# A change to a kernel

A Trainium2 kernel in raw Bass. Each change is traced through the code before it is run; then its result is given, and at the end why.

## The inputs

From the reference program:

~~~python
kernel_name = 'mk_flamingo_gated_d1_seqx_r8_3f3221'
~~~

The reference program's inputs, by name, type and shape:

~~~text
x: float32 [8, 256, 256]
ctx_2048: float32 [8, 1601, 256]
g_xattn: float32 [1]
g_ffn: float32 [1]
L0_xattn_ln_w: float32 [256]
L0_xattn_ln_b: float32 [256]
L0_xattn_wq: float32 [2048, 256]
L0_xattn_wq_scale: float32 []
L0_xattn_q_in_scale: float32 [256]
L0_xattn_wqx: float32 [2048, 256]
L0_xattn_wqx_scale: float32 []
L0_xattn_qx_in_scale: float32 [256]
L0_xattn_wk: float32 [1024, 256]
L0_xattn_wk_scale: float32 []
L0_xattn_k_in_scale: float32 [256]
L0_xattn_wv: float32 [1024, 256]
L0_xattn_wv_scale: float32 []
L0_xattn_v_in_scale: float32 [256]
L0_xattn_w_kv_x: float32 [2048, 256]
L0_xattn_qln_w: float32 [128]
L0_xattn_qln_b: float32 [128]
L0_xattn_kln_w: float32 [128]
L0_xattn_kln_b: float32 [128]
L0_xattn_qxln_w: float32 [128]
L0_xattn_qxln_b: float32 [128]
L0_xattn_kxln_w: float32 [128]
L0_xattn_kxln_b: float32 [128]
L0_xattn_wproj: float32 [256, 4096]
L0_xattn_proj_w_scale: float32 []
L0_xattn_proj_in_scale: float32 []
L0_xattn_proj_smooth: float32 [4096]
L0_ffn_router_w: float32 [8, 256]
L0_ffn_gate_up_proj: float32 [8, 256, 1024]
L0_ffn_down_proj: float32 [8, 512, 256]
L0_ffn_shared_gate_w: float32 [256, 512]
L0_ffn_shared_up_w: float32 [256, 512]
L0_ffn_shared_down_w: float32 [512, 256]
~~~

## The kernel

This version passes the check below. Parts that the changes do not touch are left out, as marked.

~~~python
from contextlib import ExitStack
import concourse.bass as bass
from concourse import mybir
ALU = mybir.AluOpType
ACT = mybir.ActivationFunctionType
AX_X = mybir.AxisListType.X
AX_XY = mybir.AxisListType.XY
F32 = mybir.dt.float32
F16 = mybir.dt.float16
BF16 = mybir.dt.bfloat16
U16 = mybir.dt.uint16
I32 = mybir.dt.int32
P = 128
B, S, H = 8, 256, 256
SC = 1601
G, HPG, D = 8, 2, 128
CK = H // P
ST = S // P
CT = (SC + P - 1) // P
LAST = SC - (CT - 1) * P
NT = ST + CT
Q = HPG * S
GW = 2 * HPG * D + 2 * D
QW = HPG * D + 2 * HPG
EW = QW + D
RW = 2 * EW
VW = D + 1
LEVER = 64.0
SLICES = (0, D, EW, EW + D, QW)
TURNED = (0, 1, 4, 2, 3)
SCALE = float(D) ** -0.5
EPS = 1e-5
FP8_MAX = 448.0
E, I = 8, 512
FC = I // P
U = E + 1
WU = CK * 2 * I + FC * H
PIECES = B * G
PIECE = U * WU // PIECES
# ... lines 40 to 51 stand in the diff
CTX_W = SC - 6 * P
KV_TILES = [(2 * j, 2) for j in range(CT // 2)] + [(CT - 1, 1)]
KT_TILES = [(0, 6), (6, 7)]
MX_W = 417
MX_STARTS = [0, 6 * P - MX_W, 6 * P, SC - MX_W]
# ... lines 57 to 75 stand in the diff
    def __init__(self, half, const):
        self.half, self.const = half, const
    def slot(self):
        return self.const % 2
    def released_before(self):
        return self.half + self.const // 2
    def ready(self):
        return self.half * 2 + (self.const + 1)
    def back(self, n):
        return Jobs(self.half, self.const - n)
    def step(self):
        self.const += 1
def plan(engine, fori):
    every = PREP_JOBS + 1
    engine.body(-1, G - 2, Jobs(0, 0), attend=False, prep=False, phase_a=True, ot=False)
    at = 2 + len(PROJECT_JOBS)
    engine.body(-1, G - 1, Jobs(0, at), attend=False, ot=False)
    at += PREP_JOBS
    engine.body(0, 0, Jobs(0, at), ot=False)
    at += PREP_JOBS
    def rest(b, last):
        half = b * (ROW_JOBS // 2)
        n = at
# ... lines 99 to 105 stand in the diff
        engine.body(b + 1, 0, Jobs(half, n), pj=True)
    half, n = rest(B - 1, True)
    engine.tail(B - 1, Jobs(half, n))
NEWTON = 3
RSQRT_STEPS = 1 + 3 * NEWTON
def rsqrt(nc, out, v, t, wait):
    yield wait(nc.vector.tensor_scalar(out.bitcast(I32), v.bitcast(I32), -0.5, float(0x5F3759DF), ALU.mult, ALU.add))
    for _ in range(NEWTON):
        yield wait(nc.vector.tensor_tensor(t, out, out, ALU.mult))
        yield wait(nc.vector.scalar_tensor_tensor(out=t, in0=t, scalar=-0.5, in1=v, op0=ALU.mult, op1=ALU.mult))
        yield wait(nc.vector.scalar_tensor_tensor(out=out, in0=t, scalar=1.5, in1=out, op0=ALU.add, op1=ALU.mult))
MOMENT_STEPS = 4 + RSQRT_STEPS
def moments(nc, stats, n, mean, rstd, tmp, eps, wait):
    me, mo, ve, vo = (stats[:, :, i] for i in (1, 4, 2, 5))
    nc.vector.tensor_tensor(tmp[0], me, mo, ALU.add)
    nc.vector.tensor_tensor(tmp[1], me, mo, ALU.subtract)
    yield wait(nc.vector.tensor_tensor(tmp[2], ve, vo, ALU.add))
    nc.vector.tensor_scalar(mean, tmp[0], 0.5, None, ALU.mult)
    yield wait(nc.vector.scalar_tensor_tensor(out=tmp[3], in0=tmp[1], scalar=0.25, in1=tmp[1], op0=ALU.mult, op1=ALU.mult))
    yield wait(nc.vector.scalar_tensor_tensor(out=tmp[3], in0=tmp[2], scalar=1.0 / n, in1=tmp[3], op0=ALU.mult, op1=ALU.add))
    yield wait(nc.vector.tensor_tensor(tmp[3], tmp[3], eps, ALU.add))
    yield from rsqrt(nc, rstd, tmp[3], tmp[2], wait)
def attention_block(nc, a, x1_dram, inv_smooth, slots, w_split):
    with ExitStack() as ctx:
        def sb(name, shape, dt):
            return ctx.enter_context(nc.sbuf_tensor(name, shape, dt))
        def sem(name):
            return ctx.enter_context(nc.semaphore(name))
        ident32 = sb("ident32", [P, P], F32)
        ident16 = sb("ident16", [P, P], F16)
        identb = sb("identb", [P, P], BF16)
        w_self = sb("w_self", [P, CK, G * 2 * EW], F16)
        wkv_hi = sb("wkv_hi", [P, CK, G * 2 * D], F16)
        wkv_lo = sb("wkv_lo", [P, CK, G * 2 * D], F16)
        w_proj = sb("w_proj", [P, 4 * G, H], F16)
        cols = sb("cols", [P, 32], F32)
        inv_scale = sb("inv_scale", [P, 4, H], F32)
# ... lines 143 to 184 left out
        with nc.sbuf_tensor("w_stage", [P, 4, WC], F32) as w_stage, \
# ... lines 186 to 194 left out
            pieces = [n for n, x in enumerate(loads) if isinstance(x[1], tuple)]
# ... lines 196 to 326 left out
        q_mag = sb("q_mag", [P, 1024], BF16)
# ... lines 328 to 370 left out
        ctx_split = sem("ctx_split")
        vself_hi_done = sem("vself_hi_done")
        kv_evac = sem("kv_evac")
        stat_step = sem("stat_step")
        self_norm = [sem("self_norm0"), sem("self_norm1")]
        norm_bias_done = sem("norm_bias_done")
        k_norm = sem("k_norm")
        selfT_hi_done = sem("selfT_hi_done")
        kxT_hi_done = sem("kxT_hi_done")
        keyed_step = sem("keyed_step")
        keyed_done = sem("keyed_done")
        mx_done = sem("mx_done")
        mx_step = sem("mx_step")
        scores_done = sem("scores_done")
        exp_done = sem("exp_done")
        plo_dve = sem("plo_dve")
        plo_pool = sem("plo_pool")
        p_free = sem("p_free")
        o_done = sem("o_done")
        o_recip = sem("o_recip")
        o_free = sem("o_free")
        q_step = sem("q_step")
        rq_step = sem("rq_step")
        ro_mag = sem("ro_mag")
        ro_sum = sem("ro_sum")
        ro_done = sem("ro_done")
        rq_mag = sem("rq_mag")
        rq_sum = sem("rq_sum")
        rq_done = sem("rq_done")
        init_done = sem("init_done")
        blank = v_lo[:, 1].rearrange("p t n -> p (t n)").bitcast(F32)[:, 0:H]
        slots_cleared = sem("slots_cleared")
        piece_loaded = sem("piece_loaded")
        piece_hi_done = sem("piece_hi_done")
        piece_lo_done = sem("piece_lo_done")
        piece_stored = sem("piece_stored")
# ... lines 407 to 413 stand in the diff
            return slot_free[jobs.slot()], jobs.released_before() + 1
        class Body:
            def index(self, b, g):
                self.b, self.g = b, g
                self.at = b * G + g
                self.pr, self.pq = self.at + 1, self.at + 2
                self.ap, self.pp = g % 2, 1 - g % 2
                self.pair = b * (G // 2) + g // 2
                self.row = b + 1 if g >= G - 2 else b
            def kv_home(self, j):
                return (self.pr, self.pp) if j == len(KV_TILES) - 1 else (self.pq, self.ap)
            def early(self):
                return isinstance(self.at, int) and self.at < 0
        class PE(Body):
            def __init__(self, pe):
                self.pe, self.seen = pe, {}
            def start(self, jobs):
                if not (isinstance(jobs.half, int) and jobs.released_before() == 0):
                    self.pe.wait_ge(slot_free[jobs.slot()], jobs.released_before())
                return work[:, jobs.slot(), :]
            def job(self, name, jobs):
                pe, w = self.pe, self.start(jobs)
                j = int(name[2:]) if name[2:] else 0
                kind, pp = name[:2], self.pp
                if kind == "XA":
                    pe.wait_ge(rq_done, (self.b + 1) * ST + ST)
                    wb = w[:, 0:512].bitcast(BF16).rearrange("p (n s) -> p n s", s=S)
                    for st in range(ST):
                        for n in range(4):
                            o = slice((j * 4 + n) * P, (j * 4 + n + 1) * P)
                            last = nc.tensor.transpose(wb[:, n, st * P:(st + 1) * P], rq[:, st, o], identb[:])
                elif kind == "SP":
                    if j == 0 and self.g == G - 2:
                        pe.wait_ge(*self.seen["XA1"])
                    for to, n, t, at in ((0, QW, 0, 0), (QW, D, 1, QW), (512, QW, 3, EW), (512 + QW, D, 2, EW + QW)):
                        for i in range(2 * CK):
# ... lines 450 to 490 left out
                elif kind in ("NS", "NC"):
                    context = int(kind == "NC")
# ... lines 493 to 496 left out
                elif kind == "OT":
                    pe.wait_ge(ro_done, self.ot)
# ... lines 499 to 510 left out
            def scores(self, k, ahead=0):
# ... lines 512 to 516 left out
                if k == 0:
                    pe.wait_ge(*self.seen["ST1"])
                    pe.wait_ge(*self.seen["NS0"])
                if k == ST:
                    pe.wait_ge(*released(self.nc_job))
                pe.wait_ge(exp_done, tile + 1)
                q = slice(0, 2) if k < ST else slice(3, 5)
                q_hi = selfT_hi[:, ap, q, :].rearrange("p h s -> p (h s)")
                q_lo = selfT_lo[:, ap, q, :].rearrange("p h s -> p (h s)")
                if k < ST:
                    k_hi, k_lo = (x[:, ap, 2, k * P:(k + 1) * P] for x in (selfT_hi, selfT_lo))
                else:
                    k_hi, k_lo = (x[:, ap, t * P:t * P + r] for x in (kxT_hi, kxT_lo))
                o = score[0:r, (ap + k) % 2, :]
                nc.tensor.matmul(o, k_hi, q_hi, start=True, stop=False)
                nc.tensor.matmul(o, k_hi, q_lo, start=False, stop=False)
                nc.tensor.matmul(o, k_lo, q_hi, start=False, stop=True).then_inc(scores_done, 1)
            def pv(self, k):
                pe, ap, a_ = self.pe, self.ap, self.at
                t = k - ST
                r = P if k < ST else rows_of(t)
                if k == 0:
                    pe.wait_ge(o_free, a_ * 2 + 1)
                if k == ST:
                    pe.wait_ge(o_free, a_ * 2 + 2)
                if k % 2 == 0:
                    pe.wait_ge(plo_dve, a_ * DVE_LO + (k // 2 + 1))
                else:
                    pe.wait_ge(plo_pool, a_ * POOL_LO + (k // 2 + 1))
                first, final = k in (0, ST), k in (ST - 1, NT - 1)
                for j in range(4):
                    o = o_ps[:, j // 3, (j % 3) * VW:(j % 3) * VW + VW]
                    ph = p_hi[0:r, k % RING, j * P:(j + 1) * P]
                    pl = p_lo[0:r, k % RING, j * P:(j + 1) * P]
                    nc.tensor.matmul(o, ph, v_hi[0:r, ap, k, :], start=first and j in (0, 3), stop=False, skip_group_check=True)
                    nc.tensor.matmul(o[:, 0:D], ph, v_lo[0:r, ap, k, :], start=False, stop=False, skip_group_check=True)
                    last = nc.tensor.matmul(o, pl, v_hi[0:r, ap, k, :], start=False, stop=final, skip_group_check=True)
                last.then_inc(p_free, 1)
# ... lines 555 to 562 stand in the diff
                    if prep and k + LEAD >= NT:
                        self.scores(k + LEAD - NT, 1)
                    for name in names:
                        self.job(name, jobs)
                    if attend:
                        self.pv(k)
            def tail(self, b, jobs):
                self.ot = b * G + G
                for name in ("OT", "PJ0", "PJ1"):
                    self.job(name, jobs)
        class ACTE(Body):
            def __init__(self, act):
                self.act = act
            def job(self, name, jobs):
                act, w, pp = self.act, work[:, jobs.slot(), :], self.pp
                j = int(name[2:]) if name[2:] else 0
                kind = name[:2]
                vp = self.kv_home(j)[1] if kind == "KV" else self.ap
                free = slot_free[jobs.slot()]
                if kind not in ("MX", "MS", "PJ"):
                    act.wait_ge(work_ready, jobs.ready())
                if kind == "XA":
                    wb = w[:, 0:512].bitcast(BF16).rearrange("p (n s) -> p n s", s=S)
                    for i in range(4):
                        n = j * 4 + i
                        last = nc.scalar.activation(xq_hi[:, n // CK, n % CK, :], wb[:, i, :], ACT.Copy, scale=col("in_scale", n))
                    last.then_inc(xq_hi_done, 1)
                elif kind == "SP":
                    nc.scalar.activation(raw_self[:, j, :].rearrange("p (s n) -> p s n", n=EW),
                                         w.rearrange("p (s n) -> p s n", n=512)[:, :, 0:EW], ACT.Copy)
                    nc.scalar.activation(v_hi[:, vp, j, 0:D], w[:, 512 + QW:512 + EW], ACT.Copy, scale=col("wv_s"))\
                        .then_inc(vself_hi_done, 1)
                elif kind == "KV":
                    t0, n = KV_TILES[j]
                    r = rows_of(t0)
                    o = w[0:r, 0:n * 2 * D].rearrange("p (t n) -> p t n", n=2 * D)
                    nc.scalar.activation(raw_k[0:r, t0:t0 + n, :], o[:, :, 0:D], ACT.Copy)
                    nc.scalar.activation(v_hi[0:r, vp, ST + t0:ST + t0 + n, 0:D], o[:, :, D:2 * D], ACT.Copy).then_inc(kv_evac, 1)
                elif kind == "ST":
                    tokens = slice(j * P, (j + 1) * P)
                    for o, n, by in ((0, 2, 0), (3, 2, 1)):
                        nc.scalar.activation(selfT_hi[:, pp, o:o + n, tokens],
                                             w[:, o * P:(o + n) * P].rearrange("p (h s) -> p h s", s=P),
                                             ACT.Identity, bias=shift[:, by:by + 1])
                    nc.scalar.activation(selfT_hi[:, pp, 2, tokens], w[:, 2 * P:3 * P], ACT.Copy).then_inc(selfT_hi_done, 1)
                elif kind == "KT":
                    c0 = KT_TILES[j][0] * P
                    n = min(SC - c0, KT_TILES[j][1] * P)
                    nc.scalar.activation(kxT_hi[:, pp, c0:c0 + n], w[:, 0:n], ACT.Copy).then_inc(kxT_hi_done, 1)
                elif kind in ("NS", "NC"):
                    at = 3 if kind == "NC" else 0
                    nc.scalar.activation(selfT_lo[0:1, pp, at:at + HPG, :].rearrange("p h s -> p (h s)"), w[0:1, 0:Q], ACT.Copy,
                                         scale=1.0 / LEVER).then_inc(free, 1)
                elif kind == "OT":
                    self.out_turned(w, free)
                jobs.step()
            def scale_self(self, n0, n1):
                self.act.wait_ge(norm_bias_done, self.pq * ST + ((n1 - 1) // 5 + 1))
                for n in range(n0, n1):
                    st, i = divmod(n, 5)
                    o = raw_self[:, st, SLICES[i] + 1:SLICES[i] + D]
                    src = bent[:, st, i, 1:D] if i < 4 else o
                    last = nc.scalar.activation(o, src, ACT.Identity, bias=norm_bias[:, st, i:i + 1], scale=rstd[:, n:n + 1])
                    if i == 4:
                        last.then_inc(self_norm[st], 1)
            def split_ctx(self, part):
                n = (self.b + 1) * len(CTX_PARTS) + part
                c0, c1 = CTX_PARTS[part]
                self.act.wait_ge(ctx_loaded, n * 16 + 16)
                nc.scalar.activation(ctx_hi[:, :, c0:c1], ctx_in[:, :, 0:c1 - c0], ACT.Copy).then_inc(ctx_hi_done, 1)
            def out_turned(self, w, free):
                g = self.cat_g
                nc.scalar.activation(catT[:, bass.ds(g * 4, 4), :].rearrange("p c s -> p (c s)"), w.bitcast(BF16)[:, 0:1024],
                                     ACT.Copy).then_inc(free, 1)
            def exp(self, k, ahead=0):
                act, a_ = self.act, (self.pr if ahead else self.at)
                ap = self.pp if ahead else self.ap
                r = P if k < ST else rows_of(k - ST)
                tile = a_ * NT + k
                act.wait_ge(scores_done, tile + 1)
                act.wait_ge(p_free, tile + 1)
                s = score[0:r, (ap + k) % 2, :]
                nc.scalar.activation(p_f[0:r, k % RING, :], s, ACT.Exp, scale=SCALE)
                nc.scalar.activation(p_hi[0:r, k % RING, :], s, ACT.Exp, scale=SCALE).then_inc(exp_done, 1)
# ... lines 647 to 653 stand in the diff
                for k, names in enumerate(steps):
                    if attend and k + 1 < NT:
                        self.exp(k + 1)
                    if prep and k + 1 == NT:
                        self.exp(0, 1)
                    for name in names:
                        self.job(name, jobs)
                    if attend and k == PIECE_HI_STEP:
                        self.act.wait_ge(piece_loaded, self.at * 16 + 16)
                        if not (isinstance(self.at, int) and self.at == 0):
                            self.act.wait_ge(piece_stored, self.at * 32)
                        nc.scalar.activation(piece_hi[:], piece[:], ACT.Copy).then_inc(piece_hi_done, 1)
                    if proj and k in SCALE_STEPS:
                        self.scale_self(*SCALE_STEPS[k])
                    if attend and proj and g in CTX_STEPS and k == CTX_STEPS[g][1] and (phase_a or g == G - 2):
                        self.split_ctx(CTX_STEPS[g][0])
            def tail(self, b, jobs):
                self.cat_g = G - 1
                self.job("OT", jobs)
# ... lines 673 to 682 stand in the diff
                self.dve = dve
            def magnitudes(self, y, wait):
                wait(nc.vector.tensor_scalar(y, y, FP8_MAX, -FP8_MAX, ALU.min, ALU.max))
                wait(nc.vector.tensor_scalar(q_mag[:].bitcast(U16), y.bitcast(U16), 0x7F80, 0x0040,
                                             ALU.bitwise_and, ALU.bitwise_or))
                return nc.vector.tensor_scalar(q_mag[:], q_mag[:], 1.5 * 2.0 ** -6, 2.0 ** 20, ALU.max, ALU.mult)
            def norm_tokens(self):
                dve, base = self.dve, (self.b + 1) * X_STEPS
                dve.wait_ge(x_loaded, (self.b + 1) * 16 + 16)
                n = [0]
                def wait(ins):
                    n[0] += 1
                    ins.then_inc(x_step, 1)
                    dve.wait_ge(x_step, base + n[0])
                for rnd in range(2):
                    for st in range(ST):
                        last = nc.vector.bn_stats(x_stats[:, st, :], xt[:, st, :])
                    wait(last)
                    for i, _ in enumerate(moments(nc, x_stats[:], H, x_mean[:], x_rstd[:], [x_tmp[:, i] for i in range(4)],
                                                  eps_x[:], wait)):
                        if i % 5 == 4:
                            yield
                    for st in range(ST):
                        last = nc.vector.tensor_scalar(xt[:, st, :], xt[:, st, :], x_mean[:, st:st + 1], x_rstd[:, st:st + 1],
                                                       ALU.subtract, ALU.mult)
                    wait(last)
                    yield
                wait(nc.vector.tensor_tensor(xt[:], xt[:], lnw_bc[:].unsqueeze(1).to_broadcast([P, ST, H]), ALU.mult))
                yield
                wait(nc.vector.tensor_tensor(xt[:], xt[:], lnb_bc[:].unsqueeze(1).to_broadcast([P, ST, H]), ALU.add))
                for st in range(ST):
                    yield
                    wait(nc.vector.tensor_tensor(rq[:, st, :].rearrange("p (t n) -> p t n", t=4),
                                                 xt[:, st, :].unsqueeze(1).to_broadcast([P, 4, H]), inv_scale[:], ALU.mult))
                assert n[0] == X_STEPS
            def token_magnitudes(self, st):
                dve, base, n = self.dve, (self.b + 1) * (2 * ST) + 2 * st, [0]
                if not (isinstance(self.b, int) and self.b < 0 and st == 0):
                    dve.wait_ge(rq_done, (self.b + 1) * ST + st)
# ... lines 722 to 728 left out
            def job(self, name, jobs):
# ... lines 730 to 790 left out
                elif kind == "PJ":
                    dve.wait_ge(work_ready, jobs.ready())
                    if j == 0:
                        dve.wait_ge(xres_loaded, self.pj * 16 + 16)
# ... lines 795 to 836 left out
                nc.vector.tensor_scalar(mx_neg[:, 4:8], mx[:, 0, 4:8], -1.0, None, ALU.mult).then_inc(mx_step, 1)
            def low(self, k, ahead=0):
                r = P if k < ST else rows_of(k - ST)
                self.dve.wait_ge(exp_done, (self.pr if ahead else self.at) * NT + (k + 1 + EXP_CREDIT))
                nc.vector.tensor_tensor(p_lo[0:r, k % RING, :], p_f[0:r, k % RING, :], p_hi[0:r, k % RING, :], ALU.subtract)\
                    .then_inc(plo_dve, 1)
            def take_outputs(self, src, g):
                dve, a_ = self.dve, self.at
                dve.wait_ge(p_free, a_ * NT + (RING + (ST if src == 0 else NT)))
                if src == 0:
                    dve.wait_ge(smooth_loaded[self.ap], self.pair * 16 + 16)
                nc.vector.reciprocal(o_rinv[:, src, 0:3], o_ps[:, 0, D:3 * VW:VW])
                nc.vector.reciprocal(o_rinv[:, src, 3:4], o_ps[:, 1, D:D + 1]).then_inc(o_recip, 1)
                dve.wait_ge(o_recip, a_ * 2 + (src + 1))
                for j in range(4):
                    last = nc.vector.scalar_tensor_tensor(
                        out=yo[:, (src * 4 + j) * P:(src * 4 + j + 1) * P], in0=o_ps[:, j // 3, (j % 3) * VW:(j % 3) * VW + D],
                        scalar=o_rinv[:, src, j:j + 1], in1=smooth[:, self.ap, (src * 2 + j // 2) * D:(src * 2 + j // 2 + 1) * D],
                        op0=ALU.mult, op1=ALU.mult)
                last.then_inc(o_free, 1)
            def round_outputs(self, a_):
                dve, base, n = self.dve, a_ * Q_STEPS, [0]
                dve.wait_ge(o_free, a_ * 2 + 3)
                def wait(ins):
                    n[0] += 1
                    ins.then_inc(q_step, 1)
                    dve.wait_ge(q_step, base + n[0])
                self.magnitudes(yo[:], wait).then_inc(ro_mag, 1)
                assert n[0] == Q_STEPS
            def split_ctx(self, part):
                c0, c1 = CTX_PARTS[part]
                self.dve.wait_ge(ctx_hi_done, (self.b + 1) * len(CTX_PARTS) + (part + 1))
                nc.vector.tensor_tensor(ctx_lo[:, :, c0:c1], ctx_in[:, :, 0:c1 - c0], ctx_hi[:, :, c0:c1], ALU.subtract)\
                    .then_inc(ctx_split, 1)
            def body(self, b, g, jobs, attend=True, prep=True, proj=True, ot=True, phase_a=False, pj=False):
                self.index(b, g)
                self.pj = b - 1
# ... lines 874 to 880 stand in the diff
                    for st in range(ST):
                        self.token_magnitudes(st)
                    for part in range(len(CTX_PARTS)):
                        self.split_ctx(part)
                for k, names in enumerate(steps):
                    if k == 0 and attend and ot:
                        self.round_outputs(self.at - 1)
                    if attend and k % 2 == 1:
                        self.low(k + 1)
                    if prep and k + 1 == NT:
                        self.low(0, 1)
                    if attend and k == ST:
# ... lines 893 to 903 stand in the diff
                                break
                    if attend and k >= 5:
                        next(tokens, None)
                    if attend and phase_a and k in MAG_STEPS:
                        self.token_magnitudes(MAG_STEPS.index(k))
                    if attend and proj and g in CTX_STEPS and k == CTX_STEPS[g][2] and (phase_a or g == G - 2):
                        self.split_ctx(CTX_STEPS[g][0])
                if attend:
                    assert next(tokens, None) is None
                    self.take_outputs(1, g)
                if first:
                    self.dve.wait_ge(slots_cleared, 16)
            def tail(self, b, jobs):
                self.pj = b
                self.round_outputs(b * G + (G - 1))
# ... lines 919 to 926 stand in the diff
            def round_sum(self, y, n, ready, done):
                self.pool.wait_ge(ready, n + 1)
                nc.gpsimd.tensor_tensor(q_sum[:], y, q_mag[:], ALU.add).then_inc(done, 1)
            def round_difference(self, dst, n, summed, done):
                self.pool.wait_ge(summed, n + 1)
                nc.gpsimd.tensor_tensor(dst, q_sum[:], q_mag[:], ALU.subtract).then_inc(done, 1)
            def key_terms(self):
                base, n = self.pq * 3, [0]
                def wait(ins):
                    n[0] += 1
                    ins.then_inc(keyed_step, 1)
                    self.pool.wait_ge(keyed_step, base + n[0])
                parts = raw_self[:].rearrange("p t (s n) -> p t s n", n=EW)
                centre, spread = (x[:, 0:10].rearrange("p (t i) -> p t i", i=5)[:, :, 0:4] for x in (mean, rstd))
                term, part = keyed[:, 0], keyed[:, 1]
                by_src = [x.rearrange("p t (s h) -> p t s h", h=HPG) for x in (term, part)]
                over = [ST, 2, HPG]
                nc.gpsimd.tensor_tensor(by_src[0], parts[:, :, :, HPG * D:HPG * D + HPG], parts[:, :, :, HPG * D + HPG:QW], ALU.add)
                nc.gpsimd.memset(raw_self[:, :, QW:QW + 1], LEVER)
                wait(nc.gpsimd.tensor_tensor(by_src[1], centre.rearrange("p t (s h) -> p t s h", h=HPG),
                                             key_mean[:].unsqueeze(1).unsqueeze(3).to_broadcast([P] + over), ALU.mult))
                wait(nc.gpsimd.tensor_tensor(term, term, part, ALU.subtract))
                wait(nc.gpsimd.tensor_tensor(term, term, spread, ALU.mult))
                nc.gpsimd.tensor_tensor(parts[:, :, :, 0:HPG * D:D], by_src[0],
                                        key_bias[:].unsqueeze(1).unsqueeze(3).to_broadcast([P] + over), ALU.add).then_inc(keyed_done, 1)
            def scale_keys(self, half):
                t0, n = KT_TILES[half]
                o = raw_k[:, t0:t0 + n, 1:D]
                nc.gpsimd.tensor_tensor(o, o, rstd[:, 10 + t0:10 + t0 + n].unsqueeze(2).to_broadcast([P, n, D - 1]), ALU.mult)
                nc.gpsimd.memset(raw_k[:, t0:t0 + n, 0:1], LEVER).then_inc(k_norm, 1)
            def round_tokens(self, st, step):
                n = (self.b + 1) * ST + st
                if step == 0:
                    self.round_sum(rq[:, st, :], n, rq_mag, rq_sum)
                else:
                    self.round_difference(rq[:, st, :], n, rq_sum, rq_done)
# ... lines 963 to 969 stand in the diff
                for k, names in enumerate(steps):
                    if attend and k % 2 == 0 and k + 1 < NT:
                        m = k + 1
                        r = P if m < ST else rows_of(m - ST)
                        pool.wait_ge(exp_done, self.at * NT + (m + 1 + EXP_CREDIT))
                        nc.gpsimd.tensor_tensor(p_lo[0:r, m % RING, :], p_f[0:r, m % RING, :], p_hi[0:r, m % RING, :],
                                                ALU.subtract).then_inc(plo_pool, 1)
                    if prep and k == LATE_NORM_STEP:
                        pool.wait_ge(stat_step, self.pr * STAT_STEPS + STAT_STEPS)
                        self.scale_keys(1)
                    if proj and k == KEY_STEP:
                        pool.wait_ge(stat_step, self.pq * STAT_STEPS + STAT_STEPS // 2)
                        self.key_terms()
# ... lines 983 to 989 stand in the diff
                        nc.gpsimd.tensor_tensor(piece_lo[:], piece[:], piece_hi[:], ALU.subtract).then_inc(piece_lo_done, 1)
                    if attend and phase_a and k in ROUND_STEPS:
                        for n in ROUND_STEPS[k]:
                            self.round_tokens(n // 2, n % 2)
                    for name in names:
                        jobs.step()
            def tail(self, b, jobs):
                n = b * G + (G - 1)
                self.round_sum(yo[:], n, ro_mag, ro_sum)
                self.round_difference(ro[:], n, ro_sum, ro_done)
        class SP(Body):
            def __init__(self, sp):
                self.sp = sp
            def load_ctx(self, row, part):
                c0, c1 = CTX_PARTS[part]
                self.sp.dma_start(ctx_in[:, :, 0:c1 - c0], a["ctxT"][bass.ds(row, 1), :, c0:c1].rearrange("a (c p) n -> p (a c) n", p=P))\
                    .then_inc(ctx_loaded, 16)
            def store_piece(self, n):
                self.sp.wait_ge(piece_lo_done, n + 1)
                for i, x in enumerate((piece_hi, piece_lo)):
                    self.sp.dma_start(w_split[bass.ds(n, 1), i].rearrange("a p n -> p (a n)"), x[:]).then_inc(piece_stored, 16)
            def load_piece(self, n):
                self.sp.dma_start(piece[:], a["w_experts"][bass.ds(n, 1)].rearrange("a p n -> p (a n)")).then_inc(piece_loaded, 16)
            def load_tokens(self, row, to, done):
                self.sp.dma_start(to[:], a["x"][bass.ds(row, 1)].rearrange("a (t p) n -> p (a t) n", p=P)).then_inc(done, 16)
            def body(self, b, g, jobs, attend=True, prep=True, proj=True, ot=True, phase_a=False, pj=False):
                sp = self.sp
                self.index(b, g)
                if phase_a and not attend:
                    sp.wait_ge(init_done, 2)
                    self.load_tokens(0, xt, x_loaded)
                    self.load_ctx(0, 0)
                    sp.wait_ge(ctx_split, 1)
                    self.load_ctx(0, 1)
                if g == 1 and not (isinstance(b, int) and b == B - 1):
                    sp.wait_ge(x_step, (b + 1) * X_STEPS)
                    self.load_tokens(b + 1, xt, x_loaded)
                    sp.wait_ge(ctx_split, (b + 1) * len(CTX_PARTS))
                    self.load_ctx(b + 1, 0)
                if attend and proj and g == G - 2:
                    sp.wait_ge(ctx_split, (b + 1) * len(CTX_PARTS) + 1)
                    self.load_ctx(b + 1, 1)
                if prep:
                    gp = (g + 1) % G
                    if attend:
                        sp.wait_ge(o_free, self.at * 2 + 1)
                    sp.dma_start(smooth[:, self.pp, :], inv_smooth[bass.ds(gp, 1), :].partition_broadcast(P).rearrange("p a n -> p (a n)"))\
                        .then_inc(smooth_loaded[self.pp], 16)
                if attend:
                    if not (isinstance(self.at, int) and self.at == 0):
# ... lines 1040 to 1046 stand in the diff
                sp.wait_ge(x1_stored, row * 16 + 16)
                self.load_tokens(row, x_res, xres_loaded)
                sp.wait_ge(*released(pj1))
                sp.dma_start(x1_dram[bass.ds(row, 1)].rearrange("a (t p) n -> p (a t) n", p=P), x_res[:]).then_inc(x1_stored, 16)
            def tail(self, b, jobs):
                self.store_piece(PIECES - 1)
                self.residual(b, Jobs(jobs.half, jobs.const + 2))
        with nc.Block() as block:
            @block.sync
            def _(sp):
                sp.wait_ge(p_free, RING)
                sp.dma_start(slots.rearrange("(j p) n -> p j n", p=P), blank.unsqueeze(1).to_broadcast([P, NB, H]))\
                    .then_inc(slots_cleared, 16)
                plan(SP(sp), sp.Fori)
                sp.wait_ge(x1_stored, 16 * B + 16)
                sp.wait_ge(slots_cleared, 16)
                sp.wait_ge(piece_stored, PIECES * 32)
            @block.tensor
            def _(pe):
                pe.wait_ge(init_done, 2)
                plan(PE(pe), pe.Fori)
            @block.scalar
            def _(act):
                act.wait_ge(init_done, 2)
                plan(ACTE(act), act.Fori)
            @block.vector
            def _(dve):
                nc.vector.memset(v_hi[:], 1.0).then_inc(exp_done, EXP_CREDIT)
                nc.vector.memset(v_lo[:], 0.0).then_inc(p_free, RING)
                nc.vector.memset(stats[:], 0.0).then_inc(init_done, 1)
                nc.vector.memset(eps_x[:], EPS).then_inc(o_free, 1)
                nc.vector.memset(x_mean[:], 0.0).then_inc(x1_stored, 16)
                nc.vector.memset(raw_k[:], 0.0).then_inc(init_done, 1)
                dve.wait_ge(init_done, 2)
                plan(DVE(dve), dve.Fori)
            @block.gpsimd
            def _(pool):
                plan(Pool(pool), pool.Fori)
TG = 4
NG = B * ST // TG
TOK = TG * P
TT = B * ST
NB = TT + E - 1
SHARED_FIRST = 3
STEPS = [("shared", r, c) for r in range(SHARED_FIRST) for c in range(FC)] + [("block", j, 0) for j in range(NB)]\
    + [("shared", r, c) for r in range(SHARED_FIRST, NG) for c in range(FC)]
NS = len(STEPS)
def experts_block(nc, a, x1, x_slots, y_slots, w_split, out):
    with ExitStack() as ctx:
# ... lines 1096 to 1100 left out
        before = sb("e_before", [P, P], BF16)
# ... lines 1102 to 1194 left out
        shared_before = [sum(1 for kind, _, _ in STEPS[:s] if kind == "shared") for s in range(NS + 1)]
# ... lines 1196 to 1200 left out
        with nc.Block() as block:
# ... lines 1202 to 1237 left out
            def _(pe):
# ... lines 1239 to 1351 left out
                for s in range(NS):
# ... lines 1353 to 1363 left out
                    if ahead < NS:
# ... lines 1365 to 1374 left out
            def _(act):
# ... lines 1376 to 1406 left out
                for s in range(NS):
# ... lines 1408 to 1417 left out
                    if kind == "block" and s + 1 < NS:
                        gate_silu(s + 1)
                    hidden_hi(s)
                    if ahead < NS and STEPS[ahead][0] == "block" and STEPS[ahead][1] == 0:
                        block_hi(0)
                    if ahead < NS and STEPS[ahead][0] == "block" and STEPS[ahead][1] + 1 < NB:
# ... lines 1424 to 1429 left out
            def _(dve):
# ... lines 1431 to 1526 left out
                for s in range(NS):
# ... lines 1528 to 1543 left out
                    if STEPS[s][0] == "block":
                        if s + 1 < NS:
# ... lines 1546 to 1548 left out
                    if ahead < NS and STEPS[ahead][0] == "block" and STEPS[ahead][1] == 0:
                        block_lo(0)
                    if ahead < NS and STEPS[ahead][0] == "block" and STEPS[ahead][1] + 1 < NB:
# ... lines 1552 to 1554 left out
                take_group(NG - 1, NS - 1)
            @block.gpsimd
            def _(pool):
# ... lines 1558 to 1577 left out
                for s in range(NS):
# ... lines 1579 to 1586 left out
                    if s == NS - FC:
# ... lines 1588 to 1593 left out
def program(nc, a, out):
    inv_smooth = nc.dram_tensor("inv_smooth", (G, 4 * D), F32, kind="Internal").ap()
    x1 = nc.dram_tensor("x1", (B, S, H), F32, kind="Internal").ap()
# ... lines 1597 to 1602 left out
def kernel(**inputs):
# ... lines 1604 to 1643 left out
    out = nc.dram_tensor("out", (B, S, H), F32, kind="ExternalOutput").ap()
    program(nc, aps, out)
    return run_bass_kernel_spmd(nc, [fed], core_ids=[0]).results[0]["out"]
~~~

## The check

Each version is built for the chip and then run in the instruction-level simulator with its race detector on. The run must end, and the outputs must be finite and agree with the reference within bounds. A version can fail by a data race, a semaphore race, a deadlock, NaN or inf, wrong values, a read of memory that it has not written, or a refusal by the build. The simulator fills memory that was never written with NaN and refuses most reads of bytes that still belong to an earlier tile.

## Change 1, to the kernel above

~~~diff
--- before.py
+++ after.py
@@ -40,12 +40,12 @@
 SHARED_PIECES = -(-WU // PIECE)
 LEAD = 2
 RING = 3
-STEP_JOBS = {0: ["KV6", "KT0"], 1: ["ST0"], 2: ["ST1", "MS0"], 3: ["MX0", "MS1"], 4: ["KV0", "MX2"], 5: ["KT1", "SP0"],
-             6: ["KV1", "NS", "MX4"], 7: ["SP1", "MX6"], 8: ["KV2", "MX1"], 9: ["MX3", "OT"], 10: ["KV3", "MX5"], 11: ["MX7"],
-             12: ["KV4"], 13: ["NC"], 14: ["KV5"]}
+STEP_JOBS = {0: ["ST0", "ST1"], 1: ["KV6"], 2: ["MS0", "KT0"], 3: ["MX0"], 4: ["KV0"], 5: ["MX4", "SP0"], 6: ["MS1", "KT1"],
+             7: ["KV1", "SP1"], 8: ["MX1", "KV2"], 9: ["OT", "MX3"], 10: ["NS"], 11: ["KV3"], 12: ["KV4", "MX6", "MX5"],
+             13: ["MX2", "MX7"], 14: ["KV5", "NC"]}
 PROJECT_JOBS = ("SP0", "SP1", "KV0", "KV1", "KV2", "KV3", "KV4", "KV5")
-ROUND_JOBS = {12: ["XA0"], 13: ["XA1"]}
-OUTPUT_JOBS = {11: ["PJ0"], 13: ["PJ1"]}
+ROUND_JOBS = {1: ["XA0"], 3: ["XA1"]}
+OUTPUT_JOBS = {10: ["PJ0"], 11: ["PJ1"]}
 PREP_JOBS = 25
 ROW_JOBS = G * (PREP_JOBS + 1) + 4
 CTX_PARTS = ((0, 6 * P), (6 * P, SC))
@@ -57,19 +57,19 @@
 CHAIN_COLS = ((0, 10 + KT_TILES[0][1]), (10 + KT_TILES[0][1], 10 + CT))
 def rows_of(t):
     return LAST if t == CT - 1 else P
-def body_jobs(attend, prep, proj, ot, phase_a, pj):
+def body_jobs(attend, prep, proj, ot, new_row, pj):
     steps = []
     for k in range(NT):
         names = []
         for n in STEP_JOBS[k]:
             if ot if n == "OT" else proj if n in PROJECT_JOBS else prep:
                 names.append(n)
-        if phase_a and attend:
+        if new_row and attend:
             names += ROUND_JOBS.get(k, [])
         if pj:
             names += OUTPUT_JOBS.get(k, [])
         steps.append(names)
-    if phase_a and not attend:
+    if new_row and not attend:
         steps[0] = sum(ROUND_JOBS.values(), []) + steps[0]
     return steps
 class Jobs:
@@ -99,7 +99,7 @@
         for g in range(1, G):
             proj, prep, phase_a = not (last and g >= G - 2), not (last and g == G - 1), not last and g == G - 3
             engine.body(b, g, Jobs(half, n), prep=prep, proj=proj, phase_a=phase_a)
-            n += len(sum(body_jobs(True, prep, proj, True, phase_a, False), []))
+            n += len(sum(body_jobs(True, prep, proj, True, proj and g == G - 2, False), []))
         return half, n
     with fori(0, B - 1) as b:
         half, n = rest(b, False)
@@ -407,7 +407,7 @@
         EXP_CREDIT = 2
         PIECE_HI_STEP, PIECE_LO_STEP = 5, 6
         CTX_STEPS = {G - 3: (0, 9, 13), G - 2: (1, 4, 6)}
-        SCALE_STEPS = {12: (0, 3), 13: (3, 6), 14: (6, 10)}
+        SCALE_STEPS = {12: (0, 4), 13: (4, 9), 14: (9, 10)}
         DVE_LO = 8
         POOL_LO = NT - DVE_LO
         def released(jobs):
@@ -555,8 +555,8 @@
             def body(self, b, g, jobs, attend=True, prep=True, proj=True, ot=True, phase_a=False, pj=False):
                 self.index(b, g)
                 self.ot = self.at
-                self.nc_job = jobs.back(1 if isinstance(b, int) and b == B - 1 and g == G - 1 else 2)
-                steps = body_jobs(attend, prep, proj, ot, phase_a, pj)
+                self.nc_job = jobs.back(1)
+                steps = body_jobs(attend, prep, proj, ot, proj and g == G - 2, pj)
                 for k, names in enumerate(steps):
                     if attend and k + LEAD < NT:
                         self.scores(k + LEAD)
@@ -647,7 +647,7 @@
             def body(self, b, g, jobs, attend=True, prep=True, proj=True, ot=True, phase_a=False, pj=False):
                 self.index(b, g)
                 self.cat_g = G - 1 if pj else g - 1
-                steps = body_jobs(attend, prep, proj, ot, phase_a, pj)
+                steps = body_jobs(attend, prep, proj, ot, proj and g == G - 2, pj)
                 if phase_a and not attend:
                     for part in range(len(CTX_PARTS)):
                         self.split_ctx(part)
@@ -673,10 +673,10 @@
                 jobs.step()
                 jobs.step()
         X_STEPS = 2 * (2 + MOMENT_STEPS) + 2 + ST
-        SELF_CHAIN = {8: 4, 9: 4, 10: 5, 11: 99}
-        LATE_CHAIN_STEP = 2
+        SELF_CHAIN = {8: 7, 9: 5, 10: 2, 11: 99}
+        LATE_CHAIN_STEP = 3
         Q_STEPS = 2
-        MAG_STEPS = (5, 9)
+        MAG_STEPS = (7, 10)
         STAT_STEPS = 2 * (1 + MOMENT_STEPS)
         class DVE(Body):
             def __init__(self, dve):
@@ -874,7 +874,7 @@
                 first = phase_a and not attend
                 normed = first or (g == 1 and not (isinstance(b, int) and b == B - 1))
                 tokens = self.norm_tokens() if normed else iter(())
-                steps = body_jobs(attend, prep, proj, ot, phase_a, pj)
+                steps = body_jobs(attend, prep, proj, ot, proj and g == G - 2, pj)
                 if first:
                     for _ in tokens:
                         pass
@@ -893,11 +893,11 @@
                         if ot:
                             self.dve.wait_ge(ro_sum, self.at)
                         self.take_outputs(0, g)
+                    for name in names:
+                        self.job(name, jobs)
                     if prep and k == LATE_CHAIN_STEP:
                         for _ in self.norms(self.pr, 1):
                             pass
-                    for name in names:
-                        self.job(name, jobs)
                     if proj:
                         for _ in range(SELF_CHAIN.get(k, 0)):
                             if next(self.chain, "done") == "done":
@@ -919,8 +919,8 @@
                 jobs.step()
                 self.job("PJ0", jobs)
                 self.job("PJ1", jobs)
-        ROUND_STEPS = {6: (0,), 8: (1,), 10: (2,), 11: (3,)}
-        LATE_NORM_STEP, KEY_STEP = 3, 11
+        ROUND_STEPS = {8: (0,), 9: (1,), 11: (2,), 12: (3,)}
+        LATE_NORM_STEP, KEY_STEP = 5, 13
         class Pool(Body):
             def __init__(self, pool):
                 self.pool = pool
@@ -963,7 +963,7 @@
             def body(self, b, g, jobs, attend=True, prep=True, proj=True, ot=True, phase_a=False, pj=False):
                 pool = self.pool
                 self.index(b, g)
-                steps = body_jobs(attend, prep, proj, ot, phase_a, pj)
+                steps = body_jobs(attend, prep, proj, ot, proj and g == G - 2, pj)
                 if phase_a and not attend:
                     for n in range(2 * ST):
                         self.round_tokens(n // 2, n % 2)
@@ -983,7 +983,7 @@
                         self.scale_keys(0)
                     if attend and ot and k == 1:
                         self.round_sum(yo[:], self.at - 1, ro_mag, ro_sum)
-                    if attend and ot and k == 4:
+                    if attend and ot and k == 6:
                         self.round_difference(ro[:], self.at - 1, ro_sum, ro_done)
                     if attend and k == PIECE_LO_STEP:
                         pool.wait_ge(piece_hi_done, self.at + 1)
@@ -1040,7 +1040,7 @@
                         self.store_piece(self.at - 1)
                     self.load_piece(self.at)
                 if pj:
-                    names = sum(body_jobs(attend, prep, proj, ot, phase_a, pj), [])
+                    names = sum(body_jobs(attend, prep, proj, ot, proj and g == G - 2, pj), [])
                     self.residual(b - 1, Jobs(jobs.half, jobs.const + names.index("PJ1")))
             def residual(self, row, pj1):
                 sp = self.sp
~~~

### Trace

1. Hunks in order.
- STEP_JOBS is reordered. ROUND_JOBS move from 12/13 to 1/3, and OUTPUT_JOBS from 11/13 to 10/11. These touch the two `work` slots, `slot_free`, `work_ready`, v_hi, raw_k, selfT, kxT, xq_hi.
- body_jobs: the parameter `phase_a` becomes `new_row`. Callers pass `proj and g == G - 2`, so XA0/XA1 move from body g=5 to body g=6.
- plan: the job count follows the same condition.
- SCALE_STEPS resplits raw_self scaling.
- nc_job becomes `jobs.back(1)`.
- SELF_CHAIN, LATE_CHAIN_STEP 3 and MAG_STEPS (7, 10) change on the DVE (q_mag, stat_step).
- The late chain now runs after the step's jobs.
- ROUND_STEPS become 8, 9, 11, 12; LATE_NORM_STEP 5, KEY_STEP 13; the `ro` difference moves from 4 to 6 on Pool (q_sum, q_mag, rq, ro).
- The SP engine's PJ1 index uses the new list.

2. Job counts. The rows hold 2+1+2+1+1+2+2+2+2+2+1+1+3+2+2 = 26 names, 25 without OT, which is PREP_JOBS. ROW_JOBS is 8*26+4 = 212, and each row still has two XA and two PJ. `rest` adds the XA pair for g=6 only when proj holds, as the bodies do. In the prologue, body(-1, 6) has proj true and attend false, so `steps[0]` gets XA0, XA1 and `Jobs(0, 10)` follows. Slot numbering agrees on all engines.

3. Does nc_job still name NC? Step 14 is now ["KV5", "NC"], so NC is last in every prep body. In the last row with proj false KV5 drops out and NC stays last. `back(1)` is right in both.

4. Can KV jobs overwrite v_hi tiles still being multiplied? KV0..KV5 go to `self.ap`, which pv(k) reads. PE issues a step's jobs before pv(k). KV0 at step 4 writes tiles 2,3 after pv(3); KV1 at 7 writes 4,5; KV2 at 8 writes 6,7 after pv(7); KV3 at 11 writes 8,9; KV4 at 12 writes 10,11 after pv(11); KV5 at 14 writes 12,13 after pv(13). SP0 and SP1 write tiles 0,1 at 5 and 7. The Trainium skill states that matmuls complete in program order, so `work_ready` covers the earlier pv.

5. raw_k: KT0 at step 2 reads tiles 0-5 before KV0 rewrites them at 4. KT1 at 6 reads tiles 6-12, with KV6 at 1 and KV3 at 11. The late chain at DVE step 3 follows KV6, Pool scales at 5, KT1 comes at 6. The self chain starts after the jobs of step 8, which include KV2, so all columns 0..15 have their source.

6. MX order: the windows 0 and 1 lie below column 768, windows 2 and 3 above. The old order placed MX0 and MX2 before KT1; the new one places MX0 and MX4 there. The job body is left out; eight jobs over four query blocks with two windows each would make even jobs depend on KT0 only. MX7 remains last before NC. Nothing printed contradicts this.

7. ST0 and ST1 at step 0 need Pool's key_terms (previous step 13) and ACT's scaling (previous step 14). Neither waits on PE's next step 0. SCALE_STEPS: n=3 needs norm_bias 1, n=8 needs 2, and n=4 and 9 increment self_norm[0] and [1] once each. There is no cycle. Scores(2) waits for NC, released by ACT at step 14, also without a cycle.

8. XA move: xq_hi for row b+1 is now written at g=6 steps 1 and 3. The last reader of row b is SP1 at g=5 step 7, earlier on PE. SP0 at g=6 step 5 waits on `self.seen["XA1"]`, set at step 3. CTX part 1 at ACT step 4 follows KV6 at step 1. These hold.

9. Who orders q_mag now? It has one buffer. DVE writes it in `magnitudes`, from token_magnitudes (g=5, steps 7 and 10) and from round_outputs at k=0 of each attending body. Pool reads it in round_sum and round_difference. In body g=5, `ROUND_STEPS[12] = (3,)` makes Pool run `tensor_tensor(dst, q_sum[:], q_mag[:], ALU.subtract).then_inc(done, 1)` at step 12, with done = rq_done.

10. The next DVE write of q_mag is body g=6, k=0: `self.round_outputs(self.at - 1)`. Its only outside wait is `dve.wait_ge(o_free, a_ * 2 + 3)`, raised by DVE's own take_outputs. Then q_step waits are DVE's own. No rq_done appears.

11. Before the change, what ordered it? XA0 ran at step 12 of g=5: PE `pe.wait_ge(rq_done, (self.b + 1) * ST + ST)`, then DVE handled XA0 before leaving the body. That chain covered Pool's last difference. Now XA0 is in g=6 step 1, and DVE reaches round_outputs at step 0 first.

12. Does any other chain reach Pool past step 12's difference? take_outputs(1) waits p_free for pv(14). The last plo_pool increment behind it is m=13, which Pool issues at the top of step 12, before `round_tokens`. keyed_done and k_norm (step 13) are consumed by PE in ST0 and KT0 of g=6, after DVE's step 0 has no need of them: round_outputs precedes the `for name in names` loop. token_magnitudes(1) at step 10 can only concern the first half's difference. MX7, KV5 and NC at steps 13-14 have, in the printed lines, no Pool dependence after step 12; the DVE job lines are partly left out.

13. Row 0 numbers: at=5, the last difference raises rq_done to 4 (2 from the prologue, 2 here). DVE in at=6 waits o_free >= 13, reached by take_outputs(1) of at=5 (1+12). Neither value depends on the other, so the DVE write of q_mag and the Pool read are unordered.

14. Deadlock through the new rounding? Pool 8 needs rq_mag from DVE 7, DVE 10 needs Pool 9, Pool 11 needs DVE 10. This is acyclic. The `ro` difference at 6 precedes DVE's 7; its guard would be in the lines left out.

15. Weighing: the slot, v_hi and chain moves hold. The q_mag read by Pool's rq difference at g=5 step 12 against round_outputs at g=6 step 0 has lost its ordering with the XA move together with the difference's own move from step 11 to step 12, behind m=13. A race detector should report it in the first row, whatever the timing of the values.

Verdict before the run: it fails with a data race (chance of passing: 9 in 100).

### Result

The version failed with a data race.

~~~text
RaceCondition: Single-core race (core 0)
WRITE(q_mag) without proper synchronization with prior op READ(q_mag) which is Pool instruction #161, but this WRITE is only synchronized with Pool instructions through #160.
Prior Instruction I-16840 :  PL TensorTensor wait:S[rq_sum]>=R[Pool_tmp_16831] out=[dt.bfloat16@rq_set+1024:[[2048, 128], [1, 1024]]] in=[dt.float32@q_sum_set:[[1024, 128], [1, 1024]], dt.bfloat16@q_mag_set:[[1024, 128], [1, 1024]]] op=AluOpType.subtract  update:S[rq_done]++1
Current Instruction I-14253 : DVE TensorScalarPtr wait:S[q_step]>=R[DVE_tmp_13363] out=[dt.uint16@q_mag_set:[[1024, 128], [1, 1024]]] in=[dt.uint16@yo_set:[[1024, 128], [1, 1024]], 32640, 64] op0=AluOpType.bitwise_and reverse0=False op1=AluOpType.bitwise_or reverse1=False apply_transpose=False is_tensor_scalar_addr=False is_scalar_tensor_tensor=False is_tensor_tensor_scan=False negate_second_output=False  update:S[q_step]++1
~~~

## Trying a fix

Steps 9 to 13 found this. The prior READ is Pool #161, the g=5 step 12 `round_difference` from q_sum and q_mag that raises rq_done. The current DVE WRITE is the `bitwise_and` in `magnitudes`, called by g=6 `round_outputs`, ordered only through Pool #160. It needs an rq_done wait.

~~~diff
--- before.py
+++ after.py
@@ -885,4 +885,6 @@
                 for k, names in enumerate(steps):
                     if k == 0 and attend and ot:
+                        if proj and g == G - 2:
+                            self.dve.wait_ge(rq_done, (self.b + 1) * ST + ST)
                         self.round_outputs(self.at - 1)
                     if attend and k % 2 == 1:
~~~

In row 0 the wait asks for 4, which Pool's step 12 difference raises. That difference needs only DVE's magnitudes from step 10 of g=5, so no cycle arises, and the next rq_done increments follow later DVE work. The last row has proj false at g=6 and skips the wait. The risk is a later fault in the moved MX, KT or norm jobs, whose lines are partly left out; the race stopped the run before most of the loop was tested. Chance of passing: 82 in 100.

The patched version passed the check.

The pass confirms that the wait cures the race, in the simulator alone; the patched version was not run on a chip. It orders slightly more than the race needs: the clamp of `yo`, which leaves `q_mag` alone, now waits too. The forecast's "needs only DVE's magnitudes" is false: at step 12 Pool first waits `exp_done` for m=13, and the difference waits `rq_sum`. Both are raised by work of g=5, so the wait still closes no cycle in the printed lines.

## Why change 1 failed

The rule comes from the message: a write must be ordered after every earlier read of the same bytes on another engine. In the starting kernel, PE waited `rq_done` for XA0 before `pv(12)`, so the `p_free` wait in `take_outputs(1)` covered that read. The Trainium skill's overview agrees that engines run in parallel and order only through semaphores, so a chip could overwrite `q_mag` mid-read and corrupt `rq`. Whether timing ever allows that is not run.

The trace in hindsight. The verdict before the run was right, and steps 9, 10, 12 and 13 decided it.

Step 11's "DVE handled XA0 before leaving the body" rests on left-out DVE lines; a printed chain through PE and `p_free` gives the same protection. Step 9's "each attending body" is too wide: body(0, 0) has `ot=False` and skips `round_outputs`. In step 5, KV0 rewrites only tiles 0 and 1 of `raw_k`; KV1 and KV2 rewrite tiles 2 to 5, later still, so the order that the step claims holds. Step 6 guessed the MX layout, and step 14's `ro` guard is unseen. The patched version's pass shows no fault from these or from the moved slots, and no deadlock, in the simulator only.

To carry over. When a job that waits for another engine's semaphore moves later, list the buffers (here `q_mag`) whose reuse that wait also protected, and check that the next writer of each is still ordered after the completion of every earlier read.
